# A change to a kernel

A Trainium2 kernel in raw Bass. Each change is traced through the code before it is run; then its result is given, and at the end why.

## The inputs

From the reference program:

~~~python
kernel_name = 'mk_gnn_ffn_d2_gnn_r8_f85f87'
~~~

The reference program's inputs, by name, type and shape:

~~~text
x: float32 [6250, 256]
src: int32 [200000]
dst: int32 [200000]
L0_gnn_W: float32 [256, 8, 32]
L0_gnn_att_src: float32 [8, 32]
L0_gnn_att_dst: float32 [8, 32]
L0_gnn_bias: float32 [256]
L0_ffn_gamma: float32 [256]
L0_ffn_beta: float32 [256]
L0_ffn_Wr: float32 [256, 8]
L0_ffn_br: float32 [8]
L0_ffn_W1: float32 [8, 256, 512]
L0_ffn_b1: float32 [8, 512]
L0_ffn_W2: float32 [8, 512, 256]
L0_ffn_b2: float32 [8, 256]
L1_gnn_W_f: float32 [128, 256]
L1_gnn_W_b: float32 [128, 256]
L1_gnn_bias_param: float32 [256]
L1_ffn_gate_w: float32 [256, 8]
L1_ffn_gate_b: float32 [8]
L1_ffn_w1: float32 [8, 256, 1024]
L1_ffn_b1: float32 [8, 1024]
L1_ffn_w2: float32 [8, 1024, 256]
L1_ffn_b2: float32 [8, 256]
~~~

## The kernel

This version passes the check below. Parts that the changes do not touch are left out, as marked.

~~~python
from contextlib import ExitStack
import concourse.bass as bass
from concourse import mybir
F32 = mybir.dt.float32
BF16 = mybir.dt.bfloat16
I32 = mybir.dt.int32
ALU = mybir.AluOpType
ACT = mybir.ActivationFunctionType
AX = mybir.AxisListType
P = 128
EPS = 1e-5
NEG_BIG = -1.0e38
CH = 16
ZCOLS = 1024
SUB = 2
STEPS = 8
TILES = STEPS * SUB
# ... lines 18 to 30 left out
        self.H = gat_W.shape[1]
        self.HD = gat_W.shape[2]
# ... lines 33 to 38 left out
        self.HW = self.HD + 1
# ... lines 40 to 55 left out
class Core:
    def __init__(self, nc, ctx):
        self.nc, self.ctx = nc, ctx
        self.used = []
    def sem(self, name):
        self.used.append(self.nc.alloc_semaphore(name))
        return self.used[-1]
# ... lines 63 to 68 left out
    def sb(self, ctx, name, shape, dt=F32):
        return ctx.enter_context(self.nc.sbuf_tensor(name, shape, dt))
    def ps(self, ctx, name, shape, dt=F32):
        return ctx.enter_context(self.nc.psum_tensor(name, shape, dt))
# ... lines 73 to 75 left out
    def __init__(self, eng, sem, start=0):
        self.eng, self.sem, self.n = eng, sem, start
# ... lines 78 to 87 left out
        self.nc, self.engine, self.row, self.depth, self.lag, self.top = nc, engine, row, depth, lag, top
# ... lines 89 to 126 left out
def setup(k, S, ins, C):
# ... lines 128 to 130 left out
    ch = k.sem("setup_chain")
    tr = k.sem("wfb_transposed")
    with ExitStack() as ctx:
# ... lines 134 to 192 left out
        def _(pe):
            pe.wait_ge(ch, 7)
# ... lines 195 to 199 left out
def project_nodes(k, S, C, tag, x_res, rhs, n_out, out_sb, xn_all=None, load_x=None, affine=None, zeroed=()):
# ... lines 201 to 209 left out
    tp = k.sem(f"{tag}_rows_transposed")
# ... lines 211 to 215 left out
    with ExitStack() as ctx:
# ... lines 217 to 249 left out
        def _(dve):
            if load_x is not None:
                dve.wait_ge(xl, 1 + 16 * (S.NT // GROUP + 1))
            def group(g, first):
                for r in range(passes):
# ... lines 255 to 268 left out
                    for j in range(GROUP):
                        if last and not first:
                            dve.wait_ge(tp, g * GROUP + (j + 1 - GROUP))
# ... lines 272 to 274 left out
                        dve.tensor_scalar(dst, src[j], mv[:, r, j, 0:1], rs[:, r, j:j + 1],
                                          ALU.subtract, ALU.mult).then_inc(ln, 1)
                        if last and affine:
                            dve.wait_ge(ln, at + (head + 3 * j + 1))
                            dve.tensor_tensor(dst, dst, affine[0][:, :], ALU.mult).then_inc(ln, 1)
# ... lines 280 to 285 left out
        def _(act):
            def root(g, r):
                act.wait_ge(ln, g * ops + (r * (head + GROUP) + 2 * GROUP))
                nc.scalar.activation(sd[:, r, :], mv[:, r, :, 1], ACT.Sqrt, bias=C.eps[:, 0:1]).then_inc(rt, 1)
            def copy_transposed(g, j):
                act.wait_ge(tp, g * GROUP + (j + 1))
# ... lines 292 to 309 left out
        def _(pe):
            def group(g, first):
                def transpose(j):
                    pe.wait_ge(ln, g * ops + (before_last + head + (j + 1) * per_row))
                    if j >= 2:
                        pe.wait_ge(tc, g * GROUP + (j - 1))
                    for c in range(2):
                        last = pe.transpose(pt[:, j % 2, c * P:(c + 1) * P], xn[:, j, c * P:(c + 1) * P],
                                            C.ident[:, :])
                    last.then_inc(tp, 1)
# ... lines 320 to 360 left out
def edge_lists(k, S, ins, T):
# ... lines 362 to 369 left out
    ch = k.sem("edge_lists_chain")
    st = k.sem("edge_lists_stored")
    with ExitStack() as ctx:
# ... lines 373 to 408 left out
        def _(sp):
# ... lines 410 to 412 left out
            def rows(dram, a):
                return dram.rearrange("(g p) c -> p g c", p=P)[:, :, a * BLK:(a + 1) * BLK]
            stores = [(4, rows(T.gat, 0), sf[:, :, :]), (5, rows(T.gat, 1), df[:, :, :]),
                      (7, T.hi[:, :], hi[:, :]), (7, T.lo[:, :], lo[:, :]),
                      (10, rows(T.gat, 2), fs[:, :, :]), (10, rows(T.gat, 3), fe[:, :, :]),
                      (10, rows(T.gnn, 0), val[:, :, :]), (10, rows(T.gnn, 1), low[:, :, :])]
            for n, out, data in stores:
                sp.wait_ge(ch, n)
# ... lines 421 to 423 left out
        def _(dve):
            c = Chain(dve, ch)
            def flat(t):
# ... lines 427 to 431 left out
            c.mark(dve.tensor_scalar(flat(hi_i), flat(si), P.bit_length() - 1, None, ALU.arith_shift_right))
            c.mark(dve.tensor_scalar(flat(sf), flat(si), float(S.ROWS - 1), None, ALU.min))
            c.mark(dve.tensor_copy(df[:, :, :], di[:, :, own]))
            dve.wait_ge(ch, 3)
            c.mark(dve.tensor_copy(hi[:, :], flat(hi_i)))
            c.mark(dve.scalar_tensor_tensor(out=lo[:, :], in0=flat(hi_i), scalar=-float(P), in1=flat(si),
                                            op0=ALU.mult, op1=ALU.add))
            c.mark(dve.scalar_tensor_tensor(out=flat(low), in0=flat(hi_i), scalar=-float(P), in1=flat(si),
                                            op0=ALU.mult, op1=ALU.add))
            c.mark(dve.scalar_tensor_tensor(out=val[:, :, :], in0=di[:, :, own], scalar=float(S.NT), in1=hi_i[:, :, :],
                                            op0=ALU.mult, op1=ALU.add))
            dve.tensor_scalar(flat(fs), flat(fs), NEG_BIG, None, ALU.mult)
            c.mark(dve.tensor_scalar(flat(fe), flat(fe), NEG_BIG, None, ALU.mult))
def edge_tables(k, S, C, ins, T):
    nc = k.nc
    NB, NJ, NQ, SG = S.BLOCKS, S.BATCHES, S.SUPER, S.SG
    GS = P // STEPS
    ld = k.sem("block_ends_loaded")
    ch = k.sem("units_chain")
# ... lines 451 to 467 left out
    tp = k.sem("codes_turned")
    tc = k.sem("codes_copied")
    cs = k.sem("codes_stored")
    with ExitStack() as ctx:
        d0 = k.sb(ctx, "block_first", [1, NB], I32)
        d1 = k.sb(ctx, "block_last", [1, NB], I32)
        e0 = k.sb(ctx, "block_first_unit", [1, NB], I32)
        e1 = k.sb(ctx, "block_last_unit", [1, NB], I32)
        gf = k.sb(ctx, "group_first", [1, NB])
        gl_f = k.sb(ctx, "group_last", [1, NB])
        row = k.sb(ctx, "unit_rows", [1, 2, 2, NB])
        un = k.sb(ctx, "unit_counts", [1, NB])
        zero = k.sb(ctx, "unit_zero", [1, NB])
        wide = k.sb(ctx, "unit_rows_wide", [P, 2, 2, NB])
        cmp = k.sb(ctx, "unit_compare", [P, NB])
        junk = k.sb(ctx, "unit_junk", [P, NB])
# ... lines 484 to 488 left out
        sb = k.sb(ctx, "step_block", [P, SG])
# ... lines 490 to 510 left out
        pw = k.ps(ctx, "unit_rows_ps", [P, 4, 512])
        pg = k.ps(ctx, "vrow_ps", [P, 2, NQ])
        px = k.ps(ctx, "step_sources_ps", [P, SUB, P])
        pt = k.ps(ctx, "codes_ps", [P, 2, 4, P])
        block = ctx.enter_context(nc.Block())
        dst = ins["dst"]
        half = -(-NB // 2)
        cuts = [(a, min(a + half, NB)) for a in (0, half)]
        @block.sync
        def _(sp):
            ends = dst[0:(NB - 1) * BLK].rearrange("(a b e) -> a b e", a=1, e=BLK)
            last = dst[(NB - 1) * BLK:S.E].rearrange("(a e) -> a e", a=1)
            sp.dma_start(d0[:, 0:NB - 1], ends[:, :, 0], allow_slow_non_contiguous=True).then_inc(ld, 16)
            sp.dma_start(d1[:, 0:NB - 1], ends[:, :, BLK - 1], allow_slow_non_contiguous=True).then_inc(ld, 16)
            sp.dma_start(d0[:, NB - 1:NB], last[:, 0:1]).then_inc(ld, 16)
            sp.dma_start(d1[:, NB - 1:NB], last[:, S.E - (NB - 1) * BLK - 1:]).then_inc(ld, 16)
# ... lines 527 to 571 left out
        def _(dve):
            c = Chain(dve, ch)
# ... lines 574 to 577 left out
            c.link(dve.tensor_tensor(rep[:, 0, :], rep[:, 0, :], rep[:, 1, :], ALU.mult))
            c.link(dve.tensor_scalar(rep[:, 1, :], C.wiota[0:UNITS, 0:1].to_broadcast([UNITS, P]), 0.0, None,
                                     ALU.is_equal))
# ... lines 581 to 585 left out
            for m, shift in enumerate((P.bit_length() - 1, QUAD.bit_length() - 1)):
# ... lines 587 to 590 left out
                c.link(dve.tensor_tensor(row[:, m, 1, 0:NB - 1], gf[:, 1:NB], gl_f[:, 0:NB - 1], ALU.is_equal))
                c.mark(dve.tensor_scalar(un[:, 0:1], gl_f[:, 0:1], 1.0, None, ALU.add))
                c.link(dve.tensor_tensor(un[:, 1:NB], gl_f[:, 1:NB], gl_f[:, 0:NB - 1], ALU.subtract))
                c.link(dve.tensor_tensor(un[:, 1:NB], un[:, 1:NB], row[:, m, 1, 0:NB - 1], ALU.add))
# ... lines 595 to 601 left out
            def place(m, groups, block_of, shared):
                for j in range(groups):
                    c.link(dve.tensor_scalar(cmp[:, :], wide[:, m, 0, :], kn[:, j:j + 1], 0.0, ALU.is_le, ALU.add,
                                             accum_out=block_of[:, j:j + 1]))
                    c.link(dve.tensor_tensor_reduce(out=junk[:, :], in0=cmp[:, :], in1=wide[:, m, 1, :], scale=1.0,
                                                    scalar=0.0, op0=ALU.mult, op1=ALU.add,
# ... lines 608 to 614 left out
            c.link(dve.tensor_scalar(s0[:, :], sw[:, :], float(P), None, ALU.mult))
# ... lines 616 to 621 left out
            c.link(dve.tensor_scalar(gc[:, :], g[:, :], float(S.CODES), None, ALU.mult))
# ... lines 623 to 632 left out
            c.link(dve.tensor_scalar(node[:, :], pg[:, 0, :], float(QUAD), quad[:, 0:1], ALU.mult, ALU.add))
# ... lines 634 to 638 left out
            c.link(dve.scalar_tensor_tensor(out=C.vlocal[:, :], in0=w_f[:, :], scalar=-float(P), in1=node[:, :],
                                            op0=ALU.mult, op1=ALU.add))
        @block.tensor
        def _(pe):
# ... lines 643 to 650 left out
            for j in range(SG):
# ... lines 652 to 654 left out
                for t in range(SUB):
                    last = pe.transpose(px[:, t, :], sr[:, j, 0, t, :], C.ident[:, :])
                last.then_inc(xp, 1)
            for j in range(NJ):
# ... lines 659 to 661 left out
                for a in range(2):
                    for t in range(2):
                        last = pe.transpose(pt[:, j % 2, 2 * a + t, :], vr[:, j, a, t * P:(t + 1) * P], C.ident[:, :])
                last.then_inc(tp, 1)
# ... lines 666 to 669 left out
        def _(act):
# ... lines 671 to 673 left out
            for j in range(NJ):
                act.wait_ge(tp, j + 1)
# ... lines 676 to 679 left out
def gat_edges(k, S, C, T, acc):
    nc = k.nc
    H, HD, HW, W, NT = S.H, S.HD, S.HW, S.W, S.NT
    NB = S.BATCH
    RING = 4
    FEATS = W - 1
    TH = TILES * H
    PIECES = 3
    HALF = TILES // 2
    PART = TILES // 4
    CHAIN = 9
    io = k.sem("gat_iota")
    cn = k.sem("gat_constants_ready")
    wt = k.sem("gat_windows_loaded")
    li = k.sems("gat_sources_loaded", RING)
    lg = k.sems("gat_flags_loaded", RING)
# ... lines 696 to 701 stand in the diff
    vr = k.sem("gat_dst_terms_read")
    us = k.sem("gat_src_terms_packed")
    xt = k.sem("gat_src_terms_turned")
    ct = k.sem("gat_tile_totals_ready")
    cm = k.sem("gat_tile_totals_moved")
    cs = k.sem("gat_tile_carries_ready")
    ce = k.sem("gat_tile_carries_moved")
    mx = k.sem("gat_maxima_ready")
    mt = k.sem("gat_maxima_turned")
    eq = k.sem("gat_exponents_ready")
    ex = k.sem("gat_numerators_ready")
    ms = k.sem("gat_messages_ready")
# ... lines 714 to 717 left out
    ch = k.sem("gat_exponent_chain")
    with ExitStack() as ctx:
        tab = k.sb(ctx, "gat_windows", [1, S.SG * P], I32)
        idx = k.sb(ctx, "gat_sources", [P, RING, TILES], I32)
        fl = k.sb(ctx, "gat_flags", [TH, RING, 2, P])
        lst = k.sb(ctx, "gat_least", [H, RING, 2, TILES])
        loc = k.sb(ctx, "gat_targets", [P, 2, TILES * P], BF16)
        g = k.sb(ctx, "gat_rows", [P, RING, TILES, W])
        oT = k.sb(ctx, "gat_onehot_T", [P, TILES, P], BF16)
        o = k.sb(ctx, "gat_onehot", [P, RING, TILES, P])
        id_b = k.sb(ctx, "gat_ident_bf", [P, P], BF16)
        sel_i = k.sb(ctx, "gat_select_int", [P, TILES], I32)
        tsel = k.sb(ctx, "gat_tile_select", [TH, TILES])
# ... lines 731 to 736 stand in the diff
        pp = k.sb(ctx, "gat_previous", [H, 1])
        car = k.sb(ctx, "gat_carries", [TH, 2])
        junk = k.sb(ctx, "gat_junk", [TH, 2, TILES])
        u = k.sb(ctx, "gat_src_terms", [P, TH])
        v = k.sb(ctx, "gat_dst_terms", [P, TILES, H])
# ... lines 742 to 749 stand in the diff
        po = k.ps(ctx, "gat_sum_ps", [P, 2, 512])
        block = ctx.enter_context(nc.Block())
        A_TOT, A_CAR, A_PREV, A_RES = 0, 2 * TILES, 4 * TILES, 4 * TILES + H
        def until(eng, sem, value):
            if not isinstance(value, int) or value > 0:
                eng.wait_ge(sem, value)
        def rounds(eng, slot, tail):
            for n in range(RING):
                slot(n, 0, n)
            with eng.Fori(1, NB // RING) as i:
                for a in range(RING):
                    slot(i * RING + a, i, RING + a)
            for n in range(NB, NB + tail):
                slot(n, n // RING, n)
# ... lines 764 to 769 left out
        def _(sp):
            sp.dma_start(tab[:, :], T.window.rearrange("(b k) -> b k", b=1)).then_inc(wt, 16)
            def slot(n, i, a):
                b = a % RING
                if a >= RING:
                    sp.wait_ge(ga[b], i * (16 * TILES))
                    sp.nop(nofuse=True)
                sp.dma_start(idx[:, b, :], T.idx[bass.ds(n, 1), :, :].rearrange("a p t -> p (a t)")).then_inc(li[b], 16)
                if a >= RING:
                    sp.wait_ge(mx, n - (RING - 1))
                    sp.nop(nofuse=True)
                rows = T.flags[bass.ds(n * TILES, TILES), :]
                sp.dma_start(fl[:, b, :, :].rearrange("p a e -> p (a e)"), rows.unsqueeze(1).to_broadcast([TILES, H, 2 * P]))\
                  .then_inc(lg[b], 16)
                sp.dma_start(lst[:, b, :, :], T.least[:, bass.ds(n * TILES, TILES)].partition_broadcast(H)).then_inc(lg[b], 16)
                if a >= 2:
                    sp.wait_ge(ot, n - 1)
                    sp.nop(nofuse=True)
                sp.dma_start(loc[:, b % 2, :], T.local[bass.ds(n * STEPS, STEPS), :].rearrange("k e -> (k e)").partition_broadcast(P))\
                  .then_inc(lt[b % 2], 16)
            rounds(sp, slot, 0)
        @block.gpsimd
        def _(pool):
            pool.iota(sel_i[:, :], pattern=[[H, TILES]], base=0, channel_multiplier=-1).then_inc(io, 1)
            def slot(n, i, a):
                b = a % RING
                pool.wait_ge(li[b], i * 16 + 16)
                pool.nop(nofuse=True)
                if a >= RING:
                    pool.wait_ge(sc, n * STEPS - STEPS * (RING - 1))
                    pool.nop(nofuse=True)
                for t in range(TILES):
                    pool.indirect_dma_start(
                        out=g[:, b, t, :], out_offset=None, in_=T.h[:, :],
                        in_offset=bass.IndirectOffsetOnAxis(ap=idx[:, b, t:t + 1], axis=0)).then_inc(ga[b], 16)
# ... lines 805 to 810 stand in the diff
                nc.scalar.copy(u[:, :].rearrange("p (t h) -> p t h", h=H),
                               g[:, b, :, 0:FEATS].rearrange("p t (h c) -> p t h c", c=HW)[:, :, :, HD]).then_inc(us, 1)
# ... lines 813 to 821 stand in the diff
                    act.wait_ge(sc, n * STEPS - STEPS * (RING - 1))
                for c in range(2):
                    act.wait_ge(tp, n * 2 + (c + 1))
                    nc.scalar.copy(o[:, b, c * HALF:(c + 1) * HALF, :], pT[:, c, :, :]).then_inc(oc, 1)
# ... lines 826 to 831 stand in the diff
            rounds(act, slot, 1)
        @block.vector
        def _(dve):
            dve.wait_ge(io, 1)
            dve.tensor_copy(run[:, 0, 0:TILES], sel_i[:, :]).then_inc(cn, 1)
            dve.memset(cb[:, :, :, :], NEG_BIG).then_inc(cn, 1)
# ... lines 838 to 862 stand in the diff
            def carries(k, a):
                b, m = a % RING, a % 2
                if not isinstance(k, int) or k > 0:
                    dve.wait_ge(cs, k)
                dve.wait_ge(cm, k + 1)
                old = cb[:, 1 - m, 0, TILES:TILES + 1]
                dve.tensor_copy(cb[:, m, 0, 0:1], old)
                dve.tensor_tensor(pp[:, :], old, fl[0:H, b, 0, 0:1], ALU.add)
                dve.tensor_tensor_scan(cb[:, m, 0, 1:TILES + 1], lst[:, b, 0, :], pH[0:H, A_TOT:A_TOT + TILES], old,
                                       ALU.add, ALU.max)
                dve.tensor_tensor_scan(cb[:, m, 1, 0:TILES][:, ::-1], lst[:, b, 1, ::-1],
                                       pH[0:H, A_TOT + TILES:A_TOT + 2 * TILES][:, ::-1], NEG_BIG,
                                       ALU.add, ALU.max).then_inc(cs, 1)
            def maxima(k, a):
                b = a % RING
                dve.wait_ge(ce, k + 1)
                for n in range(2):
                    dve.tensor_tensor_reduce(out=junk[:, n, :], in0=pH[:, A_CAR + n * TILES:A_CAR + (n + 1) * TILES],
# ... lines 881 to 887 stand in the diff
            def exponents(k, a):
                dve.wait_ge(pv, k + 1)
                dve.tensor_reduce(v[:, :, :], pV[:, :, :, :].rearrange("p t s h -> p t h s"), AX.X, ALU.add).then_inc(vr, 1)
# ... lines 891 to 897 stand in the diff
                                         op0=ALU.mult, op1=ALU.max).then_inc(ch, 1)
                dve.wait_ge(ch, k * CHAIN + 9)
                until(dve, ex, k)
                dve.tensor_tensor(q[:, 0:TH], z[:, 0:TH], z[:, TH:2 * TH], ALU.subtract)
                dve.tensor_tensor(q[0:1, TH:], z[0:1, 2 * TH:], z[0:1, TH:TH + H], ALU.subtract).then_inc(eq, 1)
            def messages(j, a, n):
                b = a % RING
                if n == 0:
# ... lines 906 to 912 stand in the diff
                dve.wait_ge(rp, j + 1)
                until(dve, ad, j * STEPS)
                rows = window(w)[:, 0:FEATS]
                dve.scalar_tensor_tensor(out=rows, in0=pH[:, A_RES:A_RES + FEATS], scalar=1.0, in1=rows,
                                         op0=ALU.add, op1=ALU.mult).then_inc(rs, 1)
            def add(j, s, w):
                dve.wait_ge(sc, j * STEPS + (s + 1))
                if s:
                    dve.wait_ge(ad, j * STEPS + s)
# ... lines 922 to 933 stand in the diff
                if now and tail:
                    w = windows(mybir.EngineType.DVE, (n - 3) * STEPS + h, STEPS)
                elif now:
                    w = [None] * h + list(windows(mybir.EngineType.DVE, (n - 2) * STEPS, h))
                elif tail:
                    w = windows(mybir.EngineType.DVE, (n - 3) * STEPS + h, h)
                if chain:
                    totals(n - 1, i - (1 if a % RING == 0 else 0), a - 1)
# ... lines 942 to 944 left out
                if now:
                    messages(n - 2, a - 2, 0)
# ... lines 947 to 949 left out
                if chain:
                    carries(n - 1, a - 1)
                if now:
                    messages(n - 2, a - 2, 1)
                if chain:
                    maxima(n - 1, a - 1)
                if now:
                    rescale(n - 2, w[h])
# ... lines 958 to 977 stand in the diff
                pe.wait_ge(oc, j * 2 + 1)
                until(pe, rs, j)
                out = pH[:, A_RES:A_RES + FEATS].rearrange("p (h c) -> p h c", c=HW)
                first = o[0:1, a % RING, 0, :]
                pe.matmul(out, first, f[:, a % 2, :].unsqueeze(2).to_broadcast([1, H, HW]), start=True, stop=False)
                pe.matmul(out, first, minus[:, :].rearrange("p (h c) -> p h c", c=HW), start=False, stop=True).then_inc(rp, 1)
# ... lines 984 to 990 stand in the diff
                          start=True, stop=True).then_inc(cm, 1)
            def move_carries(k, a):
                pe.wait_ge(cs, k + 1)
                until(pe, eq, k)
                for n in range(2):
                    pe.matmul(pH[:, A_CAR + n * TILES:A_CAR + (n + 1) * TILES], eselT[:, :],
                              cb[:, a % 2, n, n:n + TILES], start=True, stop=True)
# ... lines 998 to 1004 stand in the diff
                    pe.wait_ge(ms, j * 4 + (s // 2 + 1))
                if s == 0:
                    pe.wait_ge(oc, j * 2 + 2)
                until(pe, ad, j * STEPS + (s - 1))
                for t in range(SUB):
                    last = pe.matmul(po[:, s % 2, 0:W], o[:, b, s * SUB + t, :], g[:, b, s * SUB + t, :],
                                     start=t == 0, stop=t == SUB - 1)
                last.then_inc(sc, 1)
            def dst_terms(n, w):
                pe.wait_ge(ot, n + 1)
                for c in range(2):
                    until(pe, oc, n * 2 + (c - 1))
                    for t in range(HALF):
                        last = pe.transpose(pT[:, c, t, :], oT[:, c * HALF + t, :], id_b[:, :])
                    last.then_inc(tp, 1)
                until(pe, vr, n)
                for t in range(TILES):
                    last = pe.matmul(pV[:, t, :, :].rearrange("p s h -> p (s h)"), oT[:, t, :],
                                     C.adst[:, bass.ds(w[t // SUB], 1), :].rearrange("p a h -> p (a h)"),
                                     start=True, stop=True)
                last.then_inc(pv, 1)
            def slot(n, i, a):
                chain, now, tail = 1 <= a <= NB, 2 <= a <= NB + 1, 3 <= a <= NB + 2
                h = STEPS // 2
                if a < NB:
                    w = windows(mybir.EngineType.PE, n * STEPS, STEPS)
                if now:
# ... lines 1032 to 1039 left out
                if now:
# ... lines 1041 to 1045 left out
                if now:
                    for s in (2, 3):
                        scatter(n - 2, a - 2, s)
                if a < NB:
                    dst_terms(n, w)
                if now:
# ... lines 1052 to 1054 left out
def gat_finish(k, S, C, acc, x_res, x_dram):
    nc = k.nc
    NT, H, HD, HW, D = S.NT, S.H, S.HD, S.HW, S.D
    NG = NT // GROUP
    FEATS = S.W - 1
# ... lines 1060 to 1062 left out
    ch = k.sem("gat_finish_chain")
    with ExitStack() as ctx:
# ... lines 1065 to 1073 left out
        def _(sp):
            full, tail = rows_of(x_dram, S)
            sp.wait_ge(xm, 1)
            for g in range(NG):
                b = g % 2
                if g >= 2:
                    sp.wait_ge(ch, 3 * (g - 1))
# ... lines 1081 to 1086 left out
        def _(dve):
            heads = acc[:, :, 0:FEATS].rearrange("p n (h c) -> p n h c", c=HW)
            dve.tensor_scalar(C.out_deg[:, :], acc[:, :, FEATS], 1.0, None, ALU.add).then_inc(dn, 1)
            dve.tensor_scalar(den[:, :, :], heads[:, :, :, HD], 1e-16, None, ALU.add).then_inc(dn, 1)
# ... lines 1091 to 1093 left out
            c = Chain(dve, ch)
            for g in range(NG):
                at = slice(g * GROUP, (g + 1) * GROUP)
                shape = [P, GROUP, H, HD]
                c.link(dve.tensor_tensor(y[:, :, :].rearrange("p n (h d) -> p n h d", h=H), heads[:, at, :, 0:HD],
                                         den[:, at, :].unsqueeze(3).to_broadcast(shape), ALU.mult))
                c.link(dve.tensor_tensor(y[:, :, :], y[:, :, :], C.gat_bias[:, :].unsqueeze(1).to_broadcast([P, GROUP, D]),
# ... lines 1101 to 1104 left out
def zero_fill(eng, bufs, zf, sem):
    n = 0
    for buf in bufs:
        flat = buf.rearrange("(p r) d -> p (r d)", p=P)
        for at in range(0, flat.shape[1], ZCOLS):
            w = min(ZCOLS, flat.shape[1] - at)
            eng.dma_start(flat[:, at:at + w], zf[:, 0:w]).then_inc(sem, 16)
            n += 16
    return n
def gnn_split(k, S, C, T, z, x_res, zb3):
    nc = k.nc
    NG, W = S.NT // GROUP, S.D
    rt = k.sem("degree_roots")
    ch = k.sem("split_chain")
# ... lines 1119 to 1124 left out
    with ExitStack() as ctx:
# ... lines 1126 to 1147 left out
        def _(dve):
            c = Chain(dve, ch)
            dve.wait_ge(rt, 2)
            c.link(dve.reciprocal(C.dinv[:, :, :], sd[:, :, :]))
            def halves(out, data, swap, g):
                for a in range(2):
                    part = slice(a * P, (a + 1) * P)
                    last = dve.tensor_tensor(out[:, :, part], data[:, :, part],
                                             C.dinv[:, a ^ swap, at(g)].unsqueeze(2).to_broadcast([P, GROUP, P]), ALU.mult)
# ... lines 1157 to 1172 left out
        def _(pool):
            for g in range(NG):
                x = x_res[:, at(g), :]
                pool.tensor_tensor(x, x, C.gnn_bias[:, :].unsqueeze(1).to_broadcast([P, GROUP, W]), ALU.add).then_inc(xb, 1)
# ... lines 1177 to 1180 left out
        def _(sp):
            for g in range(NG):
                rows = slice(g * GROUP * P, (g + 1) * GROUP * P)
                sp.wait_ge(pc, 3 * g + 3)
                sp.dma_start(T.zf3[rows, :].rearrange("(i p) d -> p i d", p=P),
                             zf3[:, g % 2, :, :, :].rearrange("p i s d -> p i (s d)")).then_inc(zs[g % 2], 16)
                sp.wait_ge(xb, 2 * g + 2)
                sp.dma_start(T.x[rows, :].rearrange("(i p) d -> p i d", p=P), x_res[:, at(g), :]).then_inc(xs, 16)
# ... lines 1189 to 1191 left out
def gnn_dense(k, S, C, T, z, x_res, zb3, acc):
    nc = k.nc
    NT, NQ, NC = S.NT, S.SUPER, PAIRS
# ... lines 1195 to 1209 left out
    tp = k.sem("blocks_turned")
# ... lines 1211 to 1218 left out
    with ExitStack() as ctx:
# ... lines 1220 to 1234 left out
        pb = k.ps(ctx, "build_ps", [P, 2, 512])
        pt = k.ps(ctx, "turn_ps", [P, 2, 1024], BF16)
        py = k.ps(ctx, "back_ps", [P, 512])
        pm = k.ps(ctx, "merge_ps", [P, 512])
        pf = k.ps(ctx, "front_ps", [P, 2, 512])
        block = ctx.enter_context(nc.Block())
        def until(eng, sem, value):
            if not isinstance(value, int) or value > 0:
                eng.wait_ge(sem, value)
# ... lines 1244 to 1273 left out
        def _(dve):
            dve.wait_ge(io, 2)
            dve.tensor_copy(i2[:, :], i2_i[:, :]).then_inc(io, 1)
            dve.tensor_copy(pat[:, :, :], pat_i[:, :, :].rearrange("p h d -> p (h d)").unsqueeze(2)
                            .to_broadcast([P, CW, HITS])).then_inc(io, 1)
            dve.tensor_copy(io_b[:, :, :], C.iota[:, :].unsqueeze(2).to_broadcast([P, P, HITS])).then_inc(io, 1)
            dve.tensor_copy(id_b[:, :], C.ident[:, :]).then_inc(io, 1)
# ... lines 1281 to 1283 left out
            def onehots(q, r, k, c):
                n = c // DUO % SLOTS
                if c == 0:
                    dve.wait_ge(cl[k % SLOTS], r * 16 + 16)
                until(dve, bu, q * NC + (c + DUO - DUO * SLOTS))
                at = slice(2 * HITS * c, 2 * HITS * (c + DUO))
                for out, table, w, a in ((ol, io_b, P, 1), (oj, pat, CW, 0)):
                    shape = [P, QUADS, w, HITS]
                    last = dve.tensor_tensor(out[:, n, :, :, :],
                                             ct[:, k % SLOTS, a, at].rearrange("p (u t) -> p u t", t=HITS).unsqueeze(2)
                                             .to_broadcast(shape),
                                             table[:, :, :].unsqueeze(1).to_broadcast(shape), ALU.is_equal)
                last.then_inc(oh, 1)
            def add_front(q, k, c):
# ... lines 1298 to 1301 left out
                until(dve, ya, f - (CHUNKS - 1) if k >= 5 else 0)
                dve.tensor_tensor(yfT[:, at:at + CN], yfT[:, at:at + CN], pf[:, n, 0:CN], ALU.add).then_inc(ya, 1)
            def sum_back(q, k):
                n = (k - 1) % 2
                dve.wait_ge(yb, q)
                until(dve, mg, q - 2)
# ... lines 1308 to 1310 left out
            def add_back(q, k):
# ... lines 1312 to 1314 left out
                rows = acc[:, bass.ds(w, 2), :].rearrange("p a f -> p (a f)")
                dve.tensor_tensor(rows, rows, pm[:, 0:2 * P], ALU.add).then_inc(md, 1)
# ... lines 1317 to 1333 left out
        def _(act):
            act.wait_ge(io, 8)
            def slot(q, r, k):
                for c in range(NC):
# ... lines 1338 to 1341 left out
                    if c % 2 == 0 and c and 1 <= k <= NQ:
                        g = c // 2 - 1
                        act.wait_ge(tp, q * GROUP + (g + 1 - GROUP))
# ... lines 1345 to 1348 left out
        def _(pe):
# ... lines 1350 to 1360 left out
            def back_and_turn(q, k, g):
# ... lines 1362 to 1374 left out
                last.then_inc(tp, 1)
# ... lines 1376 to 1406 left out
def gnn_finish(k, S, C, T, z, acc, x_res):
# ... lines 1408 to 1412 left out
    tp = k.sem("front_turned")
# ... lines 1414 to 1416 left out
    with ExitStack() as ctx:
# ... lines 1418 to 1422 left out
        def _(sp):
            rows = T.x.rearrange("(i p) d -> p i d", p=P)
            for g in range(NT // GROUP):
                at = slice(g * GROUP, (g + 1) * GROUP)
                sp.dma_start(x_res[:, at, :], rows[:, at, :]).then_inc(xl[g], 16)
        @block.tensor
        def _(pe):
            for n, (a, b) in enumerate(parts):
# ... lines 1431 to 1434 left out
                last.then_inc(tp, 1)
        @block.vector
        def _(dve):
            for n, (a, b) in enumerate(parts):
                shape = [P, b - a, P]
                dve.wait_ge(tp, n + 1)
                if n >= 2:
                    dve.wait_ge(fa, n - 1)
                dve.tensor_tensor(y[:, n % 2, 0:b - a, :], pt[:, n % 2, 0:b - a, :],
                                  C.dinv[:, 1, a:b].unsqueeze(2).to_broadcast(shape), ALU.mult).then_inc(fs, 1)
# ... lines 1445 to 1459 left out
def route(k, S, C, tag, tok, logits, bias, choices, n_exp, capacity, idx_put, idx_get, weight, gtab):
    nc = k.nc
    NT, X = S.NT, n_exp
    groups = S.G1 if capacity is None else S.G2
    ch = k.sem(f"{tag}_route_chain")
# ... lines 1465 to 1469 left out
    with ExitStack() as ctx:
        lg = k.sb(ctx, f"{tag}_logits", [P, NT, X])
        t0 = k.sb(ctx, f"{tag}_t0", [P, NT, X])
        pv = k.sb(ctx, f"{tag}_pv", [P, NT, X])
        mk = k.sb(ctx, f"{tag}_masks", [P, choices, NT, X])
        both = k.sb(ctx, f"{tag}_both", [P, NT, X])
# ... lines 1476 to 1481 left out
        car = k.sb(ctx, f"{tag}_car", [P, X, NT + 1])
# ... lines 1483 to 1581 left out
        def _(act):
            act.wait_ge(ex, 1)
            if choices == 2:
                nc.scalar.activation(kp[:, :], dd[:, :], ACT.Exp).then_inc(eo, 1)
            else:
                nc.scalar.activation(pos[:, :, :], pv[:, :, :], ACT.Exp).then_inc(eo, 1)
        @block.tensor
        def _(pe):
            pe.wait_ge(mr, 1)
            flat = both[:, :, :].rearrange("p n x -> p (n x)")
            pe.matmul(pk[:, 0:NT * X], C.upper[:, :], flat, start=True, stop=True)
            pe.matmul(pt[:, 0:NT * X], C.ones[:, :], flat, start=True, stop=True).then_inc(rk, 1)
class SourceCount:
    def __init__(self, k, S, C, T, tag, ctx, first, last, out):
        self.S, self.C, self.T, self.out = S, C, T, out
# ... lines 1597 to 1613 left out
    def onehots(self, dve):
        dve.memset(self.zz[:, :], 0.0).then_inc(self.tb, 1)
        dve.tensor_copy(self.io[:, :, :], self.C.iota[:, :].unsqueeze(2).to_broadcast([P, P, 2])).then_inc(self.tb, 1)
        dve.wait_ge(self.tb, 2)
        dve.wait_ge(self.ld, 32)
        def step(i, b, t, first):
            if not first:
                dve.wait_ge(self.cu, t - 1)
            at = bass.ds(t * CH, CH)
            for out, data, w in ((self.ohl, self.lo, P), (self.ohh, self.hi, self.S.NT)):
                shape = [P, CH // 2, w, 2]
                last = dve.tensor_tensor(out[:, b, :, :, :],
                                         data[:, at].rearrange("p (u t) -> p u t", t=2).unsqueeze(2).to_broadcast(shape),
                                         self.io[:, 0:w, :].unsqueeze(1).to_broadcast(shape), ALU.is_equal)
            last.then_inc(self.co, 1)
        staged(dve, self.steps, [(0, step)], 2)
# ... lines 1630 to 1646 left out
def put_rows(k, S, tag, xn_all, idx_put, choices, buf, zeroed, count=None):
# ... lines 1648 to 1681 left out
def experts(k, S, C, tag, tok, groups, F, func, xb, yb, w1, b1, w2, b2, expert_of):
# ... lines 1683 to 1685 left out
    D = S.D
    wl = k.sems(f"{tag}_weights_loaded", 2)
    xl = k.sems(f"{tag}_rows_loaded", 2)
    tp = k.sem(f"{tag}_rows_turned")
# ... lines 1690 to 1695 left out
    with ExitStack() as ctx:
# ... lines 1697 to 1706 left out
        py = k.ps(ctx, f"{tag}_out_ps", [P, 2, 512])
# ... lines 1708 to 1729 left out
        def _(pe):
            def turn(i, b, t, first):
# ... lines 1732 to 1734 left out
                for c in range(2):
                    for q in range(Q):
                        last = pe.transpose(px[:, c, q * P:(q + 1) * P], xr[:, b, q, c * P:(c + 1) * P], C.ident[:, :])
                    last.then_inc(tp, 1)
# ... lines 1739 to 1759 left out
        def _(act):
            def hidden(i, b, t, first):
                for f in range(FC):
# ... lines 1763 to 1765 left out
                    nc.scalar.activation(hT[:, f, :], ph[:, f % 2, 0:tok], func, bias=b1s[:, b, f:f + 1]).then_inc(hc, 1)
            staged(act, groups, [(0, hidden)], 2)
        @block.vector
        def _(dve):
            def turned(i, b, t, first):
                for c in range(2):
                    dve.wait_ge(tp, t * 2 + (c + 1))
# ... lines 1773 to 1782 left out
def take_rows(k, S, tag, idx_get, choices, weight, buf, x_res, guard, out):
    nc = k.nc
    NT, D = S.NT, S.D
    parts = NT // GROUP
    gt = k.sems(f"{tag}_rows_taken", parts)
    ch = k.sem(f"{tag}_take_chain")
# ... lines 1789 to 1852 left out
def gnn_moe_kernel(nc, ins, out):
    S = Shapes(ins["x"], ins["src"], ins["L0_gnn_W"], ins["L0_ffn_W1"], ins["L1_ffn_w1"])
    NT, D, H = S.NT, S.D, S.H
    with ExitStack() as top:
        k = Core(nc, top)
        C, T = Namespace(), Namespace()
        C.ident = k.sb(top, "ident", [P, P])
        C.ones = k.sb(top, "ones", [P, P])
        C.iota = k.sb(top, "iota", [P, P])
        C.upper = k.sb(top, "upper", [P, P])
        C.lower = k.sb(top, "lower", [P, P])
        C.wiota = k.sb(top, "wiota", [P, NT])
        C.eps = k.sb(top, "eps", [P, 1])
        C.one = k.sb(top, "one", [P, 1])
        C.waug = k.sb(top, "w_aug", [P, 2, D + 2 * H])
        C.wfb = k.sb(top, "w_fb", [P, 2, D])
        C.wr = k.sb(top, "w_router", [P, 2, S.NX1])
        C.wg = k.sb(top, "w_gate", [P, 2, S.NX2])
        C.br = k.sb(top, "b_router", [P, S.NX1])
        C.bg = k.sb(top, "b_gate", [P, S.NX2])
        C.gat_bias = k.sb(top, "gat_bias", [P, D])
        C.gnn_bias = k.sb(top, "gnn_bias", [P, D])
        C.gamma = k.sb(top, "gamma", [P, D])
        C.beta = k.sb(top, "beta", [P, D])
        C.in_deg = k.sb(top, "in_deg", [P, NT])
        C.out_deg = k.sb(top, "out_deg", [P, NT])
        C.dinv = k.sb(top, "inv_root_degrees", [P, 2, NT])
        C.vnode = k.sb(top, "vrow_nodes", [P, S.SUPER], I32)
        C.vlocal = k.sb(top, "vrow_local", [P, S.SUPER])
        C.swin = k.sb(top, "super_window", [1, S.SUPER], I32)
# ... lines 1883 to 1917 left out
        def moe(tag, tok, rhs, bias, choices, X, capacity, affine, groups, F, func, xb, yb, w, guard, zeroed, store, count=None):
# ... lines 1919 to 1972 left out
~~~

## The check

Each version is built for the chip and then run in the instruction-level simulator with its race detector on. The run must end, and the outputs must be finite and agree with the reference within bounds. A version can fail by a data race, a semaphore race, a deadlock, NaN or inf, wrong values, a read of memory that it has not written, or a refusal by the build. The simulator fills memory that was never written with NaN and refuses most reads of bytes that still belong to an earlier tile.

## Change 1, to the kernel above

~~~diff
--- before.py
+++ after.py
@@ -696,6 +696,7 @@
     lt = k.sems("gat_targets_loaded", 2)
     ga = k.sems("gat_rows_gathered", RING)
     ot = k.sem("gat_onehot_T_ready")
+    ab = k.sem("gat_distances_ready")
     tp = k.sem("gat_onehot_turned")
     oc = k.sem("gat_onehot_copied")
     pv = k.sem("gat_dst_terms_ready")
@@ -731,6 +732,7 @@
         esel = k.sb(ctx, "gat_head_select", [TH, H])
         eselT = k.sb(ctx, "gat_head_select_T", [H, TH])
         minus = k.sb(ctx, "gat_minus_one", [1, FEATS])
+        nodes = k.sb(ctx, "gat_minus_node", [P, 1])
         run = k.sb(ctx, "gat_running", [TH, 2, P])
         rhs = k.sb(ctx, "gat_tile_totals", [TH, 2, TILES])
         cb = k.sb(ctx, "gat_tile_carries", [H, 2, 2, TILES + 1])
@@ -742,8 +744,9 @@
         z = k.sb(ctx, "gat_sums", [P, 2 * TH + H])
         q = k.sb(ctx, "gat_exponents", [P, TH + H])
         f = k.sb(ctx, "gat_factors", [1, 2, H])
-        pX = k.ps(ctx, "gat_src_terms_ps", [TH, P])
-        pM = k.ps(ctx, "gat_maxima_ps", [P, TH])
+        pXM = k.ps(ctx, "gat_turned_ps", [P, 2, P])
+        pX, pM = pXM[:, 0, :], pXM[:, 1, :]
+        pW = k.ps(ctx, "gat_numerators_ps", [P, TILES, H])
         pV = k.ps(ctx, "gat_dst_terms_ps", [P, TILES, PIECES, H])
         pH = k.ps(ctx, "gat_small_ps", [P, 512])
         pT = k.ps(ctx, "gat_turn_ps", [P, 2, HALF, P], BF16)
@@ -805,6 +808,7 @@
             rounds(pool, slot, 0)
         @block.scalar
         def _(act):
+            act.wait_ge(cn, 8)
             def src_terms(k, i, a):
                 b = a % RING
                 act.wait_ge(ga[b], i * (16 * TILES) + 16 * TILES)
@@ -813,9 +817,18 @@
             def numerators(k, a):
                 b = a % RING
                 act.wait_ge(eq, k + 1)
+                nc.scalar.activation(pW[:, :, :].rearrange("p t h -> p (t h)"), q[:, 0:TH], ACT.Exp)
                 nc.scalar.activation(g[:, b, :, 0:FEATS].rearrange("p t (h c) -> p t h c", c=HW)[:, :, :, HD],
                                      q[:, 0:TH].rearrange("p (t h) -> p t h", h=H), ACT.Exp)
                 nc.scalar.activation(f[:, a % 2, :], q[0:1, TH:TH + H], ACT.Exp).then_inc(ex, 1)
+            def turned_onehots(n, i, a):
+                act.wait_ge(lt[a % 2], (i * 2 + a % RING // 2) * 16 + 16)
+                until(act, tp, n * 2)
+                until(act, pv, n)
+                flat = oT[:, :, :].rearrange("p t e -> p (t e)")
+                nc.scalar.activation(loc[:, a % 2, :], loc[:, a % 2, :], ACT.Abs, bias=nodes[:, 0:1]).then_inc(ab, 1)
+                act.wait_ge(ab, n + 1)
+                nc.scalar.activation(flat, loc[:, a % 2, :], ACT.Relu, bias=C.one[:, 0:1], scale=-1.0).then_inc(ot, 1)
             def onehots(n, a):
                 b = a % RING
                 if a >= RING:
@@ -826,6 +839,9 @@
             def slot(n, i, a):
                 if 1 <= a <= NB:
                     src_terms(n - 1, i - (1 if a % RING == 0 else 0), a - 1)
+                if a < NB:
+                    turned_onehots(n, i, a)
+                if 1 <= a <= NB:
                     numerators(n - 1, a - 1)
                 if a < NB:
                     onehots(n, a)
@@ -838,25 +854,26 @@
             dve.memset(z[:, :], 0.0).then_inc(cn, 1)
             dve.memset(q[:, :], 0.0).then_inc(cn, 1)
             dve.memset(minus[:, :], -1.0).then_inc(cn, 1)
+            dve.tensor_scalar(nodes[:, :], C.wiota[:, 0:1], -1.0, None, ALU.mult).then_inc(cn, 1)
             dve.tensor_copy(id_b[:, :], C.ident[:, :]).then_inc(cn, 1)
             dve.memset(acc[:, :, :], 0.0).then_inc(cn, 1)
-            dve.wait_ge(cn, 7)
+            dve.wait_ge(cn, 8)
             dve.tensor_scalar(tsel[:, :], run[:, 0, 0:TILES], 0.0, None, ALU.is_le).then_inc(cn, 1)
             dve.tensor_scalar(run[:, 1, 0:TILES], run[:, 0, 0:TILES], -float(H), None, ALU.is_gt).then_inc(cn, 1)
-            dve.wait_ge(cn, 9)
+            dve.wait_ge(cn, 10)
             dve.tensor_tensor(tsel[:, :], tsel[:, :], run[:, 1, 0:TILES], ALU.mult).then_inc(cn, 1)
-            dve.wait_ge(cn, 10)
+            dve.wait_ge(cn, 11)
             dve.tensor_reduce(esel[:, :], C.ident[:, :].rearrange("p (t h) -> p h t", h=H), AX.X, ALU.add).then_inc(cn, 1)
             dve.wait_ge(wt, 16)
-            dve.wait_ge(cn, 12)
-            dve.tensor_copy(eselT[:, :], pX[0:H, :]).then_inc(cn, 1)
             dve.wait_ge(cn, 13)
+            dve.tensor_copy(eselT[:, :], pXM[0:H, 0, :]).then_inc(cn, 1)
+            dve.wait_ge(cn, 14)
             def totals(k, i, a):
                 b = a % RING
                 dve.wait_ge(lg[b], i * 32 + 32)
                 dve.wait_ge(xt, k + 1)
-                dve.tensor_tensor_scan(run[:, 0, :], fl[:, b, 0, :], pX[:, :], NEG_BIG, ALU.add, ALU.max).then_inc(ch, 1)
-                dve.tensor_tensor_scan(run[:, 1, ::-1], fl[:, b, 1, ::-1], pX[:, ::-1], NEG_BIG, ALU.add, ALU.max).then_inc(ch, 1)
+                dve.tensor_tensor_scan(run[:, 0, :], fl[:, b, 0, :], pX, NEG_BIG, ALU.add, ALU.max).then_inc(ch, 1)
+                dve.tensor_tensor_scan(run[:, 1, ::-1], fl[:, b, 1, ::-1], pXM[:, 0, ::-1], NEG_BIG, ALU.add, ALU.max).then_inc(ch, 1)
                 dve.wait_ge(ch, k * CHAIN + 2)
                 dve.tensor_scalar(rhs[:, 0, :], tsel[:, :], run[:, 0, P - 1:P], None, ALU.mult)
                 dve.tensor_scalar(rhs[:, 1, :], tsel[:, :], run[:, 1, 0:1], None, ALU.mult).then_inc(ct, 1)
@@ -881,7 +898,7 @@
                                              in1=tsel[:, :], scale=1.0, scalar=0.0, op0=ALU.mult, op1=ALU.add,
                                              accum_out=car[:, n:n + 1]).then_inc(ch, 1)
                 dve.wait_ge(ch, k * CHAIN + 4)
-                dve.tensor_tensor_scan(run[:, 0, :], fl[:, b, 0, :], pX[:, :], car[:, 0:1], ALU.add, ALU.max).then_inc(ch, 1)
+                dve.tensor_tensor_scan(run[:, 0, :], fl[:, b, 0, :], pX, car[:, 0:1], ALU.add, ALU.max).then_inc(ch, 1)
                 dve.wait_ge(ch, k * CHAIN + 5)
                 dve.tensor_tensor_scan(run[:, 1, ::-1], fl[:, b, 1, ::-1], run[:, 0, ::-1], car[:, 1:2],
                                        ALU.add, ALU.max).then_inc(mx, 1)
@@ -891,7 +908,7 @@
                 dve.wait_ge(vr, k + 1)
                 dve.wait_ge(mt, k + 1)
                 dve.tensor_tensor(z[:, 0:TH], u[:, :], v[:, :, :].rearrange("p t h -> p (t h)"), ALU.add).then_inc(ch, 1)
-                dve.tensor_tensor(z[:, TH:2 * TH], pM[:, :], v[:, :, :].rearrange("p t h -> p (t h)"), ALU.add).then_inc(ch, 1)
+                dve.tensor_tensor(z[:, TH:2 * TH], pM, v[:, :, :].rearrange("p t h -> p (t h)"), ALU.add).then_inc(ch, 1)
                 dve.tensor_tensor(z[0:1, 2 * TH:], pH[0:1, A_PREV:A_PREV + H], v[0:1, 0, :], ALU.add).then_inc(ch, 1)
                 dve.wait_ge(ch, k * CHAIN + 8)
                 dve.scalar_tensor_tensor(out=z[:, :], in0=z[:, :], scalar=0.2, in1=z[:, :],
@@ -906,7 +923,8 @@
                     dve.wait_ge(ex, j + 1)
                 rows = g[:, b, n * PART:(n + 1) * PART, 0:FEATS].rearrange("p t (h c) -> p t h c", c=HW)
                 dve.tensor_tensor(rows[:, :, :, 0:HD], rows[:, :, :, 0:HD],
-                                  rows[:, :, :, HD:HW].to_broadcast([P, PART, H, HD]), ALU.mult).then_inc(ms, 1)
+                                  pW[:, n * PART:(n + 1) * PART, :].unsqueeze(3).to_broadcast([P, PART, H, HD]),
+                                  ALU.mult).then_inc(ms, 1)
             def window(w):
                 return acc[:, bass.ds(w, 1), :].rearrange("p a c -> p (a c)")
             def rescale(j, w):
@@ -922,12 +940,6 @@
                 else:
                     dve.wait_ge(rs, j + 1)
                 dve.tensor_tensor(window(w), window(w), po[:, s % 2, 0:W], ALU.add).then_inc(ad, 1)
-            def onehots(n, i, a):
-                dve.wait_ge(lt[a % 2], (i * 2 + a % RING // 2) * 16 + 16)
-                until(dve, tp, n * 2)
-                until(dve, pv, n)
-                dve.tensor_scalar(oT[:, :, :].rearrange("p t e -> p (t e)"), loc[:, a % 2, :], C.wiota[:, 0:1], None,
-                                  ALU.is_equal).then_inc(ot, 1)
             def slot(n, i, a):
                 chain, now, tail = 1 <= a <= NB, 2 <= a <= NB + 1, 3 <= a <= NB + 2
                 h = STEPS // 2
@@ -958,20 +970,19 @@
                     messages(n - 2, a - 2, 2)
                     for s in (0, 1):
                         add(n - 2, s, w[h + s])
-                if a < NB:
-                    onehots(n, i, a)
+                if now:
+                    messages(n - 2, a - 2, 3)
                 if chain:
                     exponents(n - 1, a - 1)
                 if now:
-                    messages(n - 2, a - 2, 3)
                     for s in (2, 3):
                         add(n - 2, s, w[h + s])
             rounds(dve, slot, 3)
         @block.tensor
         def _(pe):
-            pe.wait_ge(cn, 11)
-            pe.transpose(pX[0:H, :], esel[:, :], C.ident[:, :]).then_inc(cn, 1)
-            pe.wait_ge(cn, 13)
+            pe.wait_ge(cn, 12)
+            pe.transpose(pXM[0:H, 0, :], esel[:, :], C.ident[:, :]).then_inc(cn, 1)
+            pe.wait_ge(cn, 14)
             pe.wait_ge(wt, 16)
             def factors(j, a):
                 pe.wait_ge(ex, j + 1)
@@ -984,7 +995,8 @@
             def turn_terms(k):
                 pe.wait_ge(us, k + 1)
                 until(pe, mx, k)
-                pe.transpose(pX[:, :], u[:, :], C.ident[:, :]).then_inc(xt, 1)
+                until(pe, eq, k)
+                pe.transpose(pX, u[:, :], C.ident[:, :]).then_inc(xt, 1)
             def move_totals(k):
                 pe.wait_ge(ct, k + 1)
                 pe.matmul(pH[0:H, A_TOT:A_TOT + 2 * TILES], esel[:, :], rhs[:, :, :].rearrange("p a t -> p (a t)"),
@@ -998,7 +1010,7 @@
                 pe.transpose(pH[0:1, A_PREV:A_PREV + H], pp[:, :], C.ident[0:H, 0:H]).then_inc(ce, 1)
             def turn_maxima(k):
                 pe.wait_ge(mx, k + 1)
-                pe.transpose(pM[:, :], run[:, 1, :], C.ident[:, :]).then_inc(mt, 1)
+                pe.transpose(pM, run[:, 1, :], C.ident[:, :]).then_inc(mt, 1)
             def scatter(j, a, s):
                 b = a % RING
                 if s % 2 == 0:
~~~

### Trace

1. Hunks in order.
- Semaphores: `ab` is added.
- SBUF: `nodes` [P, 1] is added.
- PSUM: `pX` and `pM` become halves of `pXM` [P, 2, P], and `pW` [P, TILES, H] is added.
- ACT: it waits `cn` 8 at the start, writes `pW` in `numerators`, and gains `turned_onehots` (writes `loc` and `oT`, increments `ab` and `ot`), called between `src_terms` and `numerators`.
- DVE set-up: one more `cn` increment, later counts shifted by one.
- DVE `totals`, `maxima`, `exponents`: new names for `pX` and `pM`.
- `messages` reads `pW` instead of the HD column of `g`.
- DVE `onehots` is removed, and `messages(…, 3)` moves ahead of `exponents`.
- PE: shifted `cn` counts, and `turn_terms` also waits `eq`.

2. PSUM size. `C.ident` viewed as "p (t h)" with t = 16 gives H = 8 and TH = 128. Before, `pX` and `pM` held 512 B each, `pV` 1536 B, `pH` 2 KiB, `pT` 2·8·128·2 = 4 KiB, `po` 4 KiB. With one bank per small tensor that is 1+1+1+1+2+2 = 8. Now `pXM` has 1024 B in one bank and `pW` 512 B in one bank, with the rest unchanged: 8 again. `nodes` adds 4 B of data per partition in SBUF.

3. The `cn` counts. DVE increments: `run` copy 1, `cb` 2, `z` 3, `q` 4, `minus` 5, `nodes` 6, `id_b` 7, `acc` 8. After the wait for 8, `tsel` gives 9 and `run[:, 1]` gives 10. After the wait for 10, the product is 11. After the wait for 11, `esel` is 12. PE waits 12 and its transpose gives 13; DVE waits 13 and the copy gives 14; both wait 14. Could ACT's `wait_ge(cn, 8)` be met without `nodes`? Increments 9 onward follow DVE's own wait for 8, so the first eight are exactly these. `nodes` is written before ACT reads it.

4. Values of the new one-hot. Abs gives |loc − p| with `bias=nodes`, nodes = −wiota[:, 0], the same column the removed `is_equal` compared with. Relu of `1 − that` gives 1 at distance 0 and 0 at any distance of 1 or more. Does bf16 spoil it? Distances within 0..127 are exact integers in bf16; a larger distance rounds but stays at least 1. The scheme needs integer entries in `T.local`. Their writer is left out, but as window positions compared for equality with a partition number they fit that. `C.one` is filled in left-out lines; its name and [P, 1] shape fit a bias of 1. ACT computes func(scale·in + bias), so `scale=-1.0` is used as intended.

5. Hazards on `loc` and `oT`. Abs writes `loc` in place and Relu reads it: `act.wait_ge(ab, n + 1)` separates them, as a same-engine read-after-write needs. For n = 5 (i = 1, a = 5) the load wait is `lt[1]` ≥ (2 + 0)·16 + 16 = 48, the third load of slot 1 (n = 1, 3, 5). SP reloads slot n%2 after `ot` ≥ n − 1, so Relu n−2 is complete. `oT` is overwritten after `tp` ≥ 2n and `pv` ≥ n, covering both PE readers of trip n−1. For n = 0 both waits are skipped and nothing was read. At the tail `a < NB` ends production at NB − 1, matching PE's `dst_terms`.

6. `pW` has one buffer. Could `numerators(k)` overwrite it while `messages(k−1)` still reads? `numerators(k)` waits `eq` ≥ k+1, raised by the last op of `exponents(k)` in DVE slot k+1. That slot runs messages(k−1) parts 0, 1, 2 and, through the move, 3 before `exponents(k)`. DVE's queue is strict FIFO, but is part 3 complete by then? `exponents(k)` also waits for its own increments, `ch` ≥ 9k+9, between them; these come from ops queued behind part 3, and the Trainium skill's account of VectorE has a later op start only as the earlier pipeline drains. A later op's completion therefore covers it. Had part 3 stayed after `exponents`, this would have raced. In the other direction, messages(k, 0) waits `ex` ≥ k+1, raised by the third activation after the `pW` write.

7. The HD column of `g` is still written by the second activation, and scatter needs it. PE waits `ms`, which follows DVE's wait on `ex`, so it is ordered. The multiply writes only 0:HD, hence no overlap with ACT's column.

8. Bank sharing of `pX` and `pM`. The Trainium skill's PSUM page makes a PE write beside a VectorE read in one bank and quadrant a collision even at disjoint columns. PE writes `pX` in `turn_terms(k)`: waits `mx` ≥ k (the scans of `pX` done) and the new `eq` ≥ k (the read of `pM` in `exponents(k−1)` done). PE writes `pM` in `turn_maxima(k)`: waits `mx` ≥ k+1, raised by the final scan, which itself waits `ch` for the scan reading `pX`. DVE reads `pX` after `xt` and `pM` after `mt`. Every pair is closed. For k = 0, PE has waited `cn` 14, past the `eselT` copy. Each transpose clears the bank's bits but not its data, and nothing accumulates there.

9. Does the added `eq` wait make a cycle? `turn_terms(n−1)` needs `us` n, raised by ACT in slot n, and `eq` n−1. `exponents(n−2)` in DVE slot n−1 needs `pv` n−1 (PE slot n−2), `mt` n−1 (PE trip for n−2) and `ex` n−2. None depends on the transpose for n−1. The exact PE call order is left out, but `move_carries(k)` already holds PE for `eq` ≥ k.

10. Does the ACT order make a cycle? In slot n, `turned_onehots(n)` needs `pv` n: `dst_terms(n−1)` needs `ot` n and `oc` up to 2(n−1), both from ACT slots up to n−1, and `vr` n−1 from `exponents(n−2)`. That op needs `ex` n−2 from ACT slot n−2. `numerators(n−1)` then waits `eq` n, which needs `pv` n and `mt` n, neither from a later ACT op; the `src_terms(n−1)` feeding `mt` n has already issued. `onehots(n)` waits `tp` from `dst_terms(n)`, which needs `ot` n+1, already issued. The visible waits contain no cycle.

11. DVE waits removed with the block: `lt`, `tp`, `pv`. `exponents` carries its own `pv` ≥ k+1, so nothing visible leaned on them. `u` is rewritten by `src_terms(k)` after `numerators(k−1)` waited `eq` ≥ k, past both readers.

12. `pH`. Moving part 3 does not touch it. `factors(k)` waits `ex` k+1, after `eq` k+1, so the read of A_PREV is done; `move_totals(k+1)` waits `ct`, raised by DVE after `exponents(k)`. Unchanged and ordered.

13. Operands. ACT writes fp32 to PSUM, which is legal. The multiply has one PSUM input, [P, 4, 8, HD] with the last step 0, and one SBUF input. `pXM[:, 0, ::-1]` reverses only the free dimension. No printed line still indexes the old `pX[:, :]`.

14. Weighing. No fault was found in the printed lines. The riskiest access is the single-buffered `pW` write, closed by `act.wait_ge(eq, k + 1)` together with the earlier `messages(n - 2, a - 2, 3)`; next is the shared bank, closed by `until(pe, eq, k)`. What remains open is PE's left-out order and the allocation of banks. The forecast is that the version passes.

Verdict before the run: it passes the check (chance of passing: 85 in 100).

### Result

The version passed the check. It also gave the right result on a Trainium2 chip.

## Why change 1 passed

A near version failed with a data race:

~~~text
PsumBankConflict: PSUM bank conflict (core 0): Activation WRITE(gat_numerators_ps) and the earlier DVE READ(gat_numerators_ps) both use PSUM bank 1, partitions 0-31, and nothing orders them: the earlier instruction is DVE instruction #412 and engine Activation is only synchronized with DVE instructions through #411.
Prior Instruction I-2568 : DVE TensorTensor out=[dt.float32@gat_rows_set+3180:[[16960, 128], [265, 4], [33, 8], [1, 32]]] in=[dt.float32@gat_rows_set+3180:[[16960, 128], [265, 4], [33, 8], [1, 32]], dt.float32@gat_numerators_ps_set+96:[[256, 128], [1, 32], [0, 32]]] op=AluOpType.mult  update:S[gat_messages_ready]++1
[cut]
~~~

From that version to this one:

~~~diff
--- before.py
+++ after.py
@@ -747,5 +747,5 @@
         pXM = k.ps(ctx, "gat_turned_ps", [P, 2, P])
         pX, pM = pXM[:, 0, :], pXM[:, 1, :]
-        pW = k.ps(ctx, "gat_numerators_ps", [P, 2, TILES, H])
+        pW = k.ps(ctx, "gat_numerators_ps", [P, TILES, H])
         pV = k.ps(ctx, "gat_dst_terms_ps", [P, TILES, PIECES, H])
         pH = k.ps(ctx, "gat_small_ps", [P, 512])
@@ -818,5 +818,5 @@
                 b = a % RING
                 act.wait_ge(eq, k + 1)
-                nc.scalar.activation(pW[:, a % 2, :, :].rearrange("p t h -> p (t h)"), q[:, 0:TH], ACT.Exp)
+                nc.scalar.activation(pW[:, :, :].rearrange("p t h -> p (t h)"), q[:, 0:TH], ACT.Exp)
                 nc.scalar.activation(g[:, b, :, 0:FEATS].rearrange("p t (h c) -> p t h c", c=HW)[:, :, :, HD],
                                      q[:, 0:TH].rearrange("p (t h) -> p t h", h=H), ACT.Exp)
@@ -924,5 +924,5 @@
                 rows = g[:, b, n * PART:(n + 1) * PART, 0:FEATS].rearrange("p t (h c) -> p t h c", c=HW)
                 dve.tensor_tensor(rows[:, :, :, 0:HD], rows[:, :, :, 0:HD],
-                                  pW[:, a % 2, n * PART:(n + 1) * PART, :].unsqueeze(3).to_broadcast([P, PART, H, HD]),
+                                  pW[:, n * PART:(n + 1) * PART, :].unsqueeze(3).to_broadcast([P, PART, H, HD]),
                                   ALU.mult).then_inc(ms, 1)
             def window(w):
@@ -971,8 +971,9 @@
                     for s in (0, 1):
                         add(n - 2, s, w[h + s])
+                if now:
+                    messages(n - 2, a - 2, 3)
                 if chain:
                     exponents(n - 1, a - 1)
                 if now:
-                    messages(n - 2, a - 2, 3)
                     for s in (2, 3):
                         add(n - 2, s, w[h + s])
@@ -995,4 +996,5 @@
                 pe.wait_ge(us, k + 1)
                 until(pe, mx, k)
+                until(pe, eq, k)
                 pe.transpose(pX, u[:, :], C.ident[:, :]).then_inc(xt, 1)
             def move_totals(k):
~~~

The fragile place is the single-buffered `pW`: ACT writes it in `numerators(k)`, while DVE's `messages(k-1, …)` must have finished reading it. `act.wait_ge(eq, k + 1)`, which also orders the read of `q`, covers `pW` only because `messages(n - 2, a - 2, 3)` stands before `exponents(n - 1, a - 1)`, whose last op raises `eq`. That order puts the fourth read ahead of the increment ACT waits for.

The near version ran part 3 after `exponents`. Its message fits. The reading DVE multiply takes `gat_numerators_ps_set+96`, and 96 = 3·4·8 is part 3 of buffer 0. It is DVE instruction #412, while ACT is synchronized only through #411, likely the op that raised `eq`. The conflicting ACT write is likely `numerators(1)`.

That version had two buffers, `pW[:, a % 2, …]`, of 128 floats each. A 256-float row is 1024 B, so both lie in one 2 KiB bank. The deciding rule is in the message and the skill's PSUM page: accesses by two engines to one bank and quadrant must be ordered, even at disjoint columns. A second buffer in the bank therefore bought nothing. The move of part 3 is the cure, and one buffer then suffices. The added `until(pe, eq, k)` guards the bank of `pXM` and does not order this pair.

The trace in hindsight. The forecast was right. Step 6 decided it: it found the one-buffer hazard, the order of part 3 against `exponents(k)`, and said "Had part 3 stayed after `exponents`, this would have raced", which the near version's run shows for its two buffers in one bank.

One support in step 6 is too strong: "has a later op start only as the earlier pipeline drains". The skill's VectorE page says a next op that is not held starts earlier. The `ch` ≥ 9k+9 wait and the queue order remain, and the message counts order through #411.

The recounted values (8 banks, `cn` 14, `lt` 48) hold. The pass settles step 10's cycle doubt, and step 9's, which rested on left-out PE order. Step 4 leaned on left-out writers of `T.local` and `C.one`; the run and the chip agree.

To carry over. When an operand moves into PSUM between two engines, check that every reader of its bank is queued before the op whose semaphore releases the next writer, or is ordered against that writer by another wait. A second buffer inside the same bank does not remove that need.
